# A change to a kernel

A Trainium2 kernel in raw Bass. Each change is traced through the code before it is run; then its result is given, and at the end why.

## The inputs

The reference program's inputs, by name, type and shape:

~~~text
x: float32 [1354, 256]
adj: float32 [1354, 1354]
L0_gnn_W: float32 [256, 256]
L0_gnn_a: float32 [512, 1]
L0_gnn_wtrans: float32 [512, 256]
L0_ffn_ln_scale: float32 [256]
L0_ffn_ln_bias: float32 [256]
L0_ffn_shared_in_w: float32 [1024, 256]
L0_ffn_shared_out_w: float32 [256, 512]
L0_ffn_shared_out_b: float32 [256]
L0_ffn_expert_in_w: float32 [1024, 256]
L0_ffn_expert_out_weight: float32 [8, 256, 512]
L0_ffn_expert_out_bias: float32 [8, 256]
L0_ffn_group_gate_w: float32 [2, 256]
L0_ffn_expert_gate_w: float32 [8, 256]
L0_ffn_group_bias: float32 [2]
L0_ffn_expert_bias: float32 [8]
~~~

## The kernel

This version passes the check below. Parts that the changes do not touch are left out, as marked.

~~~python
from contextlib import ExitStack
import concourse.bass as bass
from concourse import mybir
P = 128
F32 = mybir.dt.float32
F16 = mybir.dt.float16
BF16 = mybir.dt.bfloat16
ALU = mybir.AluOpType
ACT = mybir.ActivationFunctionType
AX_X = mybir.AxisListType.X
BIG = 1e30
NO_NEIGHBOUR = -1e29
# ... lines 13 to 15 left out
X_SCALE = 2.0 ** 5
W_SCALE = 2.0 ** 8
V_SCALE = 2.0 ** 6
P_LOG_SCALE = 9.010913347279288
H_SCALE = 2.0 ** 4
CNT_SCALE = 2.0 ** 6
# ... lines 22 to 24 left out
SWIGLU_STEPS = 2
def gnn_moe_kernel(nc, x, adj, gat_w, gat_a, wtrans, ln_pair, sh_in, sh_out, sh_out_b,
                   ex_in, ex_out, ex_out_b, group_gate, expert_gate, group_bias, expert_bias, out):
    N, C = x.shape
    T = -(-N // P)
    NP = T * P
    LAST = N - (T - 1) * P
    KC = C // P
    H = sh_out.shape[0]
    KH = H // P
    E = ex_out.shape[1]
    G = group_gate.shape[1]
    EG = E // G
    VW = C + 1
    ROWS = 7
    UNITS = [(0, 4), (4, 4), (8, T - 8)]
    NU = len(UNITS)
# ... lines 42 to 45 left out
    X_PARTS = [(0, 2), (2, 6), (6, T - 1)]
    NORM_PARTS = [(0, 4), (4, 8), (8, T)]
    assert C == 256 and KH == 4 and E == 8 and T == 11 and LAST > 64
    with ExitStack() as ctx:
        def sb(name, shape, dt=F32):
            return ctx.enter_context(nc.sbuf_tensor(name, shape, dt))
        def sem(name):
            return ctx.enter_context(nc.semaphore(name))
# ... lines 54 to 56 left out
        v_hi = sb("v_hi", [P, T, 2, VW + 1], F16)
        v_lo = sb("v_lo", [P, T, 2, C], F16)
# ... lines 59 to 68 left out
        bias_rows = sb("bias_rows", [E + 1, C])
        bias_hi = sb("bias_hi", [E + 1, C], F16)
        bias_lo = sb("bias_lo", [E + 1, C], F16)
        mean_hi = sb("mean_hi", [ROWS, 2, VW + 1], F16)
        mean_lo = sb("mean_lo", [ROWS, 2, C], F16)
        ident_b = sb("ident_b", [P, P], BF16)
        ident_h = sb("ident_h", [P, P], F16)
        ident_f = sb("ident_f", [P, P])
# ... lines 77 to 90 left out
        mrow = sb("mrow", [ROWS, 2, P], BF16)
# ... lines 92 to 126 left out
        inp = early(T * C).rearrange("p (t c) -> p t c", c=C)
        inp_hi = sb("inp_hi", [P, KC, NP], F16)
        inp_lo = sb("inp_lo", [P, KC, NP], F16)
        wt_hi = sb("wt_hi", [P, 2 * KC, C], F16)
        wt_lo = sb("wt_lo", [P, 2 * KC, C], F16)
        gw_sb = early(KC * C).rearrange("p (k c) -> p k c", c=C)
        ga_sb = early(2 * C).rearrange("p (k c) -> p k c", c=C)
        wa_out = early(C)
        row_sum = sb("row_sum", [P, 2, KC])
        row_mean = sb("row_mean", [P, KC])
        summed = early(NP // 2).bitcast(F16)
        mean_x = sb("mean_x", [P, 2, KC, ROWS], F16)
# ... lines 139 to 144 left out
        norm0 = sb("norm0", [P, 2, T])
        t_rest = sb("t_rest", [P, 2, T])
        mean_f = sb("mean_f", [ROWS, 2, C])
        psum = ctx.enter_context(nc.psum_tensor("psum", [P, 8, 512], F32))
        q_ps = [psum[:, 0, :], psum[:, 1, :]]
        acc_ps = [psum[:, 2, :], psum[:, 3, :]]
# ... lines 151 to 160 stand in the diff
        cnt_ps = f_ps[2].bitcast(F16)
        x_in = [sem(f"x_in{i}") for i in range(len(X_PARTS) + 1)]
        gat_in = sem("gat_in")
        small_in = sem("small_in")
        staged = [sem(f"staged{n}") for n in range(STAGES)]
        x_pad = sem("x_pad")
        consts = sem("consts")
# ... lines 168 to 174 left out
        inp_h = sem("inp_h")
        normed0 = sem("normed0")
        rows_done = sem("rows_done")
        inp_l = sem("inp_l")
        t_mm = sem("t_mm")
        s_mm = sem("s_mm")
        sums_ready = sem("sums_ready")
        row_mean_done = sem("row_mean_done")
# ... lines 183 to 187 left out
        vl_done = sem("vl_done")
        t_rows_tr = sem("t_rows_tr")
        t_rows_done = sem("t_rows_done")
        mean_mm = sem("mean_mm")
        mean_done = sem("mean_done")
# ... lines 193 to 196 left out
        bias_done = sem("bias_done")
# ... lines 198 to 202 left out
        mrow_tr = sem("mrow_tr")
        mrow_ready = sem("mrow_ready")
# ... lines 205 to 242 left out
        def after(eng, s, n):
            if not isinstance(n, int) or n > 0:
                eng.wait_ge(s, n)
        def hold():
            nc.vector.memset(carrier[:, :], 0.0)
        class Chain:
            def __init__(self, eng, s, per_tile):
                self.eng, self.s, self.per_tile = eng, s, per_tile
            def tile(self, t):
                self.t, self.k = t, 0
            def link(self, ins):
                self.k += 1
                ins.then_inc(self.s, 1)
                self.eng.wait_ge(self.s, self.t * self.per_tile + self.k)
            def done(self):
                assert self.k == self.per_tile, (self.s, self.k)
        def weight_list():
# ... lines 260 to 263 left out
            lst.append((sh_out.rearrange("(k p) c -> p k c", p=P), so_hi[:, :, :], so_lo[:, :, :]))
            for half in range(2):
                for k in range(KH):
                    e = slice(half * E // 2, (half + 1) * E // 2)
                    c = slice(half * E // 2 * C, (half + 1) * E // 2 * C)
# ... lines 269 to 275 stand in the diff
                eng.wait_ge(w_lo_pool, BY_POOL.index(n) + 1)
            else:
                eng.wait_ge(w_lo, BY_ACT_DVE.index(n) + 1)
        def stage_view(n, like):
            v = stage[:, n % STAGES, :]
# ... lines 281 to 287 left out
        def _(sp):
            for n, (a, b) in enumerate(X_PARTS):
                sp.dma_start(xall[:, a:b, :], x[a * P:b * P, :].rearrange("(t p) c -> p t c", p=P)).then_inc(x_in[n], 16)
            sp.wait_ge(x_pad, 1)
            for row, part, n in TAIL:
                sp.dma_start(xall[part:part + n, T - 1, :], x[row:row + n, :]).then_inc(x_in[-1], 16)
# ... lines 294 to 335 left out
        def _(pool):
            nc.gpsimd.memset(xall[:, T - 1, :], 0.0).then_inc(x_pad, 1)
            steps = [0]
            def link(ins):
                steps[0] += 1
                ins.then_inc(pool_chain, 1)
                pool.wait_ge(pool_chain, steps[0])
# ... lines 343 to 370 left out
            def rstd(t):
                pool.wait_ge(stats1, t + 1)
                nc.gpsimd.tensor_tensor(mv[:, 3:4], mv[:, 2:3], neg_half[:, 0:1], ALU.pow).then_inc(rstd1, 1)
            def weight_split(n):
# ... lines 375 to 380 left out
                nc.gpsimd.tensor_scalar(st, st, W_SCALE, 1.0, ALU.mult, ALU.mult).then_inc(w_pool_chain, 1)
                pool.wait_ge(w_pool_chain, k + 2)
                nc.gpsimd.tensor_tensor(flat_free(lo), st, flat_free(hi), ALU.subtract).then_inc(w_lo_pool, 1)
            def lows(t, u):
                w = UNITS[u][1] * P
                pool.wait_ge(phi_done, NU * t + u + 1)
                nc.gpsimd.tensor_tensor(p_lo[:, u, :, 0:w], prob[:, u % 2, :, 0:w], p_hi[:, u, :, 0:w], ALU.subtract).then_inc(plo_done, 1)
            def flat_low(t):
                pool.wait_ge(flat_h, t + 1)
                nc.gpsimd.tensor_tensor(flat_lo[:, :, :], flat[:, :, :], flat_hi[:, :, :], ALU.subtract).then_inc(flat_l, 1)
            def hid_low(t, w):
                pool.wait_ge(hhi_done[w], t + 1)
                nc.gpsimd.tensor_tensor(h_lo[:, w, :, :], hid[:, :].rearrange("p (k n) -> p k n", k=KH),
                                        h_hi[:, w, :, :], ALU.subtract).then_inc(hlo_done[w], 1)
            def tile(t, attn, ffn):
                f = t - 1
                if ffn:
                    flat_low(f)
                if attn:
                    lows(t, 0)
                    lows(t, 1)
                if ffn:
                    hid_low(f, 0)
                if attn:
                    lows(t, 2)
                if ffn:
# ... lines 407 to 415 stand in the diff
            tile(T, False, True)
        @block.scalar
        def _(act):
            def weight_hi(n):
                src, hi, _ = weights[n]
                act.wait_ge(staged[n % STAGES], 16 * (n // STAGES + 1))
                nc.scalar.activation(flat_free(hi), stage[:, n % STAGES, :], ACT.Copy, scale=W_SCALE).then_inc(w_hi, 1)
            def normalise(t):
                act.wait_ge(normed0, t + 1)
                nc.scalar.activation(inp[:, t, :], xall[:, t, :], ACT.Identity, bias=norm0[:, 1, t:t + 1],
# ... lines 426 to 432 stand in the diff
                if t >= 1:
                    inp_high(t - 1)
# ... lines 435 to 454 stand in the diff
                for j in range(j0, j1):
                    nc.scalar.activation(ramp[:, j, :], s_row[:, i], ACT.Relu, bias=t_ramp[:, j:j + 1], scale=1.0 - SLOPE).then_inc(ramp_ready, 1)
            def exps(t, u):
                w = UNITS[u][1] * P
                for s in range(2):
                    act.wait_ge(z_done[s], NU * t + u + 1)
                pr = prob[:, u % 2, :, 0:w]
                nc.scalar.activation(pr, pr, ACT.Exp).then_inc(exp_done, 1)
            def highs(t, u):
                w = UNITS[u][1] * P
                act.wait_ge(exp_done, NU * t + u + 1)
                after(act, att_done, NU * (t - 1) + u + 1)
                nc.scalar.activation(p_hi[:, u, :, 0:w], prob[:, u % 2, :, 0:w], ACT.Copy).then_inc(phi_done, 1)
            def mrow_copy(t):
                act.wait_ge(mrow_tr, t + 1)
                nc.scalar.activation(mrow[:, :, :], mrow_ps[0:ROWS, 0:2 * P].rearrange("p (s n) -> p s n", s=2), ACT.Copy).then_inc(mrow_ready, 1)
            def elu_part(t):
                act.wait_ge(new_neg, t + 1)
                nc.scalar.activation(elu[:, :], elu[:, :], ACT.Exp).then_inc(elu_exp, 1)
            def flat_part(t):
                act.wait_ge(flat_tr, t + 1)
                ps = f_ps[0][:, 0:KC * P].rearrange("p (k n) -> p k n", k=KC)
                after(act, flat_l, t)
                for k in range(KC):
                    nc.scalar.activation(flat[:, k, :], ps[:, k, :], ACT.Identity, bias=lnsb[:, 1, k:k + 1],
                                         scale=lnsb[:, 0, k:k + 1]).then_inc(flat_f, 1)
                act.wait_ge(flat_f, KC * (t + 1))
                nc.scalar.activation(flat_hi[:, :, :], flat[:, :, :], ACT.Copy).then_inc(flat_h, 1)
            def tanhs(t, w):
                act.wait_ge(in_mm[w], t + 1)
                nc.scalar.activation(gact[:, :], f_ps[2 - 2 * w], ACT.Tanh, scale=0.5 / (X_SCALE * W_SCALE)).then_inc(tanh_done[w], 1)
            def hid_high(t, w):
                act.wait_ge(hid_done[w], t + 1)
                after(act, *((so_mm, t) if w == 0 else (pair_mm, NPAIR * t)))
                nc.scalar.activation(h_hi[:, w, :, :], hid[:, :].rearrange("p (k n) -> p k n", k=KH), ACT.Copy).then_inc(hhi_done[w], 1)
            def route_exp(t):
                act.wait_ge(negmax, t + 1)
                nc.scalar.activation(e8[:, :], z8[:, :], ACT.Exp, bias=route[:, 0:1], accum_out=route[:, 1:2]).then_inc(e8_done, 1)
# ... lines 493 to 536 stand in the diff
            ramps(0, 0, 4)
            v_high(4)
            ramps(0, 4, 8)
            v_high(5)
            ramps(0, 8, T)
            v_high(6)
            act.wait_ge(t_rows_tr, 1)
            nc.scalar.activation(t_rows[:, :, :], t_rows_ps[0:6, 0:NP].rearrange("p (t n) -> p t n", n=P), ACT.Copy).then_inc(t_rows_done, 1)
# ... lines 545 to 562 stand in the diff
            def link(ins):
                steps[0] += 1
                ins.then_inc(start_chain, 1)
                dve.wait_ge(start_chain, steps[0])
            def weight_lo(n):
                _, hi, lo = weights[n]
                dve.wait_ge(w_hi, BY_ACT_DVE.index(n) + 1)
                nc.vector.scalar_tensor_tensor(out=flat_free(lo), in0=stage[:, n % STAGES, :], scalar=W_SCALE, in1=flat_free(hi),
                                               op0=ALU.mult, op1=ALU.subtract).then_inc(w_lo, 1)
            def statistics(a, b):
                for t in range(a, b):
                    link(nc.vector.bn_stats(bn0[:, t, :], xall[:, t, :]))
                    nc.vector.bn_aggr(mv0[:, t, :], bn0[:, t, :]).then_inc(stats0, 1)
            def norms(part):
                a, b = NORM_PARTS[part]
                dve.wait_ge(rstd0, part + 1)
                link(nc.vector.tensor_scalar(norm0[:, 0, a:b], rs0[:, a:b], X_SCALE, None, ALU.mult))
                nc.vector.scalar_tensor_tensor(out=norm0[:, 1, a:b], in0=mv0[:, a:b, 0], scalar=-1.0, in1=norm0[:, 0, a:b],
# ... lines 581 to 613 stand in the diff
                dve.wait_ge(st_cols_ready, 1)
                nc.vector.tensor_scalar(st_col[:, :, :], st_cols_ps.rearrange("p (t s) -> p t s", s=2), 1.0 / (X_SCALE * W_SCALE),
                                        None, ALU.mult).then_inc(tcols, 1)
                dve.wait_ge(tcols, 1)
                nc.vector.tensor_scalar(t_ramp[:, :], st_col[:, :, 1], 1.0 - SLOPE, None, ALU.mult).then_inc(tcols, 1)
                nc.vector.tensor_scalar(slope_s[:, :], st_col[:, :, 0], -SLOPE, None, ALU.mult)
                r, q = t_rest[:, 0, :], t_rest[:, 1, :]
                link(nc.vector.tensor_scalar(r, st_col[:, :, 1], SLOPE, None, ALU.mult))
                link(nc.vector.tensor_copy(t_parts[:, :, 3], r))
                link(nc.vector.tensor_tensor(q, r, t_parts[:, :, 3], ALU.subtract))
                link(nc.vector.tensor_copy(t_parts[:, :, 4], q))
                nc.vector.tensor_tensor(t_parts[:, :, 5], q, t_parts[:, :, 4], ALU.subtract).then_inc(tcols, 1)
            prep = Chain(dve, prep_chain, PREP_STEPS)
            def column(cols, t):
                return cols[:, t:t + 1] if isinstance(t, int) else cols[:, bass.ds(t, 1)]
            def prepare_mask(t, last=False):
                prep.tile(t)
                dve.wait_ge(adj_in, (T + 1) * 16 if last else (t + 1) * 16)
                after(dve, q_ready[1], NU * t)
                nc.vector.tensor_scalar(madj[:, 0:N], adj_sb[:, :], 0.0, -BIG, ALU.is_le, ALU.mult).then_inc(madj_ready, 1)
                dve.wait_ge(madj_ready, t + 1)
            top, neg_bottom = stat[:, 8:9], stat[:, 9:10]
            def prepare_max(s):
                hold()
                prep.link(nc.vector.tensor_tensor_reduce(out=ttr_out[:, :], in0=madj[:, 0:N], in1=t_row[:, 0:N], scale=1.0,
                                                         scalar=-2 * BIG, op0=(ALU.add, ALU.subtract)[s], op1=ALU.max,
                                                         accum_out=(top, neg_bottom)[s]))
            def prepare_shift(t):
# ... lines 642 to 660 left out
            def scores(t, u):
# ... lines 662 to 671 left out
            def tail_start(t):
# ... lines 673 to 684 left out
            def tail_middle(t):
                dve.wait_ge(elu_exp, t + 1)
                tails.link(nc.vector.scalar_tensor_tensor(out=x1[:, :], in0=elu[:, :], scalar=-1.0, in1=x1[:, :], op0=ALU.add, op1=ALU.add))
                tails.link(nc.vector.bn_stats(bn[:, :], x1[:, :]))
                hold()
                tails.link(nc.vector.bn_aggr(mv[:, 0:2], bn[:, :]))
                nc.vector.tensor_scalar(mv[:, 2:3], mv[:, 1:2], 1.0 + EPS, EPS * EPS, ALU.mult, ALU.add).then_inc(stats1, 1)
            def tail_end(t):
                dve.wait_ge(rstd1, t + 1)
                after(dve, flat_tr, t)
                nc.vector.tensor_scalar(y[:, :], x1[:, :], mv[:, 0:1], mv[:, 3:4], ALU.subtract, ALU.mult).then_inc(y_ready, 1)
                tails.done()
            gates_c = Chain(dve, gate_chain, GATE_STEPS)
            def gate(t):
# ... lines 699 to 705 left out
                for g in range(G):
                    e = slice(g * EG, (g + 1) * EG)
                    ins = nc.vector.tensor_scalar(z8[:, e], gl[:, G + g * EG:G + (g + 1) * EG], pen[:, g:g + 1], None, ALU.add)
# ... lines 709 to 726 left out
                nc.vector.tensor_scalar(comb[:, :], comb[:, :], route[:, 4:5], 1.0 / (H_SCALE * W_SCALE), ALU.mult, ALU.mult).then_inc(comb_ready, 1)
                gates_c.done()
            swi = Chain(dve, swiglu_chain, SWIGLU_STEPS)
            def swiglu(t, w):
                if w == 0:
                    swi.tile(t)
                a, b = f_ps[2 - 2 * w], f_ps[3 - 2 * w]
                dve.wait_ge(tanh_done[w], t + 1)
                swi.link(nc.vector.scalar_tensor_tensor(out=gact[:, :], in0=gact[:, :], scalar=1.0, in1=a, op0=ALU.add, op1=ALU.mult))
                after(dve, hlo_done[1 - w], t + w)
                nc.vector.scalar_tensor_tensor(out=hid[:, :], in0=b, scalar=0.5 * H_SCALE / (X_SCALE * W_SCALE) ** 2, in1=gact[:, :],
                                               op0=ALU.mult, op1=ALU.mult).then_inc(hid_done[w], 1)
            def add_shared(t):
                dve.wait_ge(so_mm, t + 1)
                after(dve, out_stored, 16 * t)
                nc.vector.scalar_tensor_tensor(out=acc_o[:, :], in0=f_ps[3][:, 0:C], scalar=1.0 / (H_SCALE * W_SCALE), in1=x1[:, :],
                                               op0=ALU.mult, op1=ALU.add).then_inc(so_used, 1)
            def add_pair(t, p):
# ... lines 745 to 748 left out
                else:
                    dve.wait_ge(pair_used, NPAIR * t + p)
                dve.wait_ge(pair_mm, NPAIR * t + p + 1)
                nc.vector.scalar_tensor_tensor(out=acc_o[:, :], in0=bank[:, 0:C], scalar=comb[:, 2 * p:2 * p + 1],
                                               in1=acc_o[:, :], op0=ALU.mult, op1=ALU.add).then_inc(half_added, 1)
# ... lines 754 to 821 stand in the diff
            v_low(0)
            prepare_max(1)
            v_low(1)
# ... lines 825 to 846 stand in the diff
            mm = nc.tensor.matmul
            pe.wait_ge(consts, 1)
# ... lines 849 to 858 stand in the diff
                for n, (k, h, x) in enumerate(parts):
                    ins = mm(st_cols_ps[:, 2 * t:2 * t + 2], lhsT=x[:, k, t * P:(t + 1) * P], rhs=wa_parts[:, h, k, :],
                             start=(n == 0), stop=(n == len(parts) - 1))
                return ins
            def st_row(row_ps, s, c, tiles):
                n0, n1 = c * 512, min((c + 1) * 512, NP)
                pe.wait_ge(inp_l, tiles)
# ... lines 866 to 908 stand in the diff
                ins.then_inc(mean_mm, 1)
            def mrow_part(t):
                pe.wait_ge(mcol_ready, t + 1)
                for s in range(2):
                    ins = nc.tensor.transpose(mrow_ps[0:ROWS, s * P:(s + 1) * P], mcol[:, s, :], ident_b[:, :])
                ins.then_inc(mrow_tr, 1)
            def shifts(t, u):
                j0, n = UNITS[u]
                pe.wait_ge(mrow_ready, t + 1)
                for s in range(2):
                    after(pe, z_done[s], NU * t + u)
                    for j in range(n):
                        o = q_ps[s][:, j * P:(j + 1) * P]
                        mm(o, lhsT=t_rows[:, j0 + j, :], rhs=mrow[0:6, s, :], start=True, stop=False)
                        ins = mm(o, lhsT=madj[:, (j0 + j) * P:(j0 + j + 1) * P], rhs=ident_b[:, :], start=False, stop=True)
                    ins.then_inc(q_ready[s], 1)
            def attend(t, u):
                j0, n = UNITS[u]
                pe.wait_ge(plo_done, NU * t + u + 1)
                if u == 0:
                    after(pe, acc_used, t)
                for s in range(2):
                    for j in range(n):
# ... lines 932 to 934 left out
                        ins = mm(acc_ps[s][:, 0:VW], lhsT=p_lo[:, u, s, i], rhs=v_hi[:, j0 + j, s, 0:VW], start=False, stop=False)
                    if u == NU - 1:
                        mm(acc_ps[s][:, 0:C], lhsT=mrow[:, s, :], rhs=mean_lo[:, s, :], start=False, stop=False)
                        ins = mm(acc_ps[s][:, 0:VW], lhsT=mrow[:, s, :], rhs=mean_hi[:, s, 0:VW], start=False, stop=True)
                ins.then_inc(att_done, 1)
            def flat_transposes(t):
                pe.wait_ge(y_ready, t + 1)
                after(pe, pair_used, NPAIR * (t - 1) + 1)
                for k in range(KC):
                    ins = nc.tensor.transpose(f_ps[0][:, k * P:(k + 1) * P], y[:, k * P:(k + 1) * P], ident_f[:, :])
                ins.then_inc(flat_tr, 1)
            def gate_logits(t):
                pe.wait_ge(flat_f, KC * (t + 1))
                for k in range(KC):
                    ins = mm(logit_ps, lhsT=flat[:, k, :], rhs=gates[:, k, :], start=(k == 0), stop=(k == KC - 1))
                ins.then_inc(logits, 1)
            def hidden(t, w):
                pe.wait_ge(flat_l, t + 1)
                for half in range(2):
# ... lines 954 to 960 left out
                    for c in range(KH):
                        cols = slice(half * H + c * P, half * H + (c + 1) * P)
                        terms = [(a, b, k) for k in range(KC) for a, b in ((in_hi, flat_hi), (in_hi, flat_lo), (in_lo, flat_hi))]
                        for n, (a, b, k) in enumerate(terms):
                            ins = mm(bank[:, c * P:(c + 1) * P], lhsT=a[:, w, k, cols], rhs=b[:, k, :], start=(n == 0), stop=(n == len(terms) - 1))
                ins.then_inc(in_mm[w], 1)
            def counts(t):
                pe.wait_ge(cnt_ready, t + 1)
                pe.wait_ge(hid_done[0], t + 1)
                nc.tensor.transpose(cnt_ps[0:E + 1, 0:P], cnt[:, 0:E + 1], ident_h[:, :]).then_inc(cnt_tr, 1)
            def shared_out(t):
                pe.wait_ge(hlo_done[0], t + 1)
                pe.wait_ge(cnt_copied, t + 1)
                o = f_ps[3][:, 0:C]
                for k in range(KH):
                    mm(o, lhsT=h_hi[:, 0, k, :], rhs=so_hi[:, k, :], start=(k == 0), stop=False)
                    mm(o, lhsT=h_hi[:, 0, k, :], rhs=so_lo[:, k, :], start=False, stop=False)
                    mm(o, lhsT=h_lo[:, 0, k, :], rhs=so_hi[:, k, :], start=False, stop=False)
                mm(o, lhsT=cnt_t[:, :], rhs=bias_lo[:, :], start=False, stop=False)
                mm(o, lhsT=cnt_t[:, :], rhs=bias_hi[:, :], start=False, stop=True).then_inc(so_mm, 1)
            def expert_pair(t, p):
                pe.wait_ge(hlo_done[1], t + 1)
                if p == 1:
                    pe.wait_ge(cnt_copied, t + 1)
                if p == 2:
                    pe.wait_ge(so_used, t + 1)
                bank = f_ps[PAIR_BANK[p]]
                cols = slice(2 * p * C, (2 * p + 2) * C)
                for k in range(KH):
                    mm(bank, lhsT=h_hi[:, 1, k, :], rhs=ew[:, 0, k, cols], start=(k == 0), stop=False)
# ... lines 991 to 1057 stand in the diff
            ins.then_inc(t_rows_tr, 1)
            for j in range(5, 9):
                v_tile(j)
# ... lines 1061 to 1072 stand in the diff
    import concourse.bacc as bacc
    from concourse.bass_utils import run_bass_kernel_spmd
    def arr(name):
        return np.asarray(inputs[name])
    laid = {
        "x": arr("x"),
# ... lines 1079 to 1103 left out
~~~

## The check

Each version is built for the chip and then run in the instruction-level simulator with its race detector on. The run must end, and the outputs must be finite and agree with the reference within bounds. A version can fail by a data race, a semaphore race, a deadlock, NaN or inf, wrong values, a read of memory that it has not written, or a refusal by the build. The simulator fills memory that was never written with NaN and refuses most reads of bytes that still belong to an earlier tile. The race detector takes semaphore waits and drains, with what follows from them, as order. Queue order serves between TensorE's matmuls and transposes, except in the row-tile case below; on another engine it does not order a compute instruction's write after an earlier compute instruction's read, whatever the distance. It also counts as data races, when nothing orders them, two engines on one PSUM bank and 32-partition quadrant, reads included; two matmuls from different row tiles of one tiling mode into one bank and quadrant; and two Pool instructions in which different Q7 cores both read or both write the same 16 partitions, the cores being counted from each operand's start partition. A wait on an engine's compute instruction covers its earlier compute instructions. Most reads of SBUF or PSUM bytes last written under another tensor's name are refused, padding included.

## Change 1, to the kernel above

~~~diff
--- before.py
+++ after.py
@@ -151,10 +151,10 @@
         f_ps = [psum[:, 4 + i, :] for i in range(4)]
         s_ps = psum[:, 2:5, :].rearrange("p b n -> p (b n)")
         t_ps = psum[:, 5:8, :].rearrange("p b n -> p (b n)")
-        tr_ps = [psum[:, n, 0:KC * P] for n in (0, 3, 4, 7)]
+        tr_ps = [psum[:, n, 0:KC * P] for n in (0, 3, 4, 7, 6)]
         st_cols_ps = psum[:, 1, 0:2 * T]
-        v_ps = [psum[:, n, :] for n in (6, 7, 4)]
-        mean_ps = v_ps[T % 3][0:ROWS, :]
+        v_ps = [psum[:, n, :] for n in (0, 6, 7, 4)]
+        mean_ps = v_ps[T % 4][0:ROWS, :]
         mrow_ps = f_ps[1].bitcast(BF16)
         t_rows_ps = psum[:, 2:4, :].rearrange("p b n -> p (b n)").bitcast(BF16)
         logit_ps = f_ps[0][:, C:C + G + E]
@@ -269,7 +269,7 @@
                     lst.append((ex_out[k * P:(k + 1) * P, e, :], ew[:, 0, k, c], ew[:, 1, k, c]))
             return lst
         weights = weight_list()
-        BY_POOL = [2, 4, 6, 8, 10, 12]
+        BY_POOL = [2, 3, 4, 5, 8, 10, 12]
         BY_ACT_DVE = [n for n in range(len(weights)) if n not in BY_POOL]
         def low_done(eng, n):
             if n in BY_POOL:
@@ -407,9 +407,12 @@
                     hid_low(f, 1)
                 if attn:
                     rstd(t)
-            for n in BY_POOL:
+            for n in BY_POOL[:-1]:
                 weight_split(n)
-            tile(0, True, False)
+            for u in range(NU):
+                lows(0, u)
+            weight_split(BY_POOL[-1])
+            rstd(0)
             tile(1, True, True)
             with pool.Fori(2, T) as t:
                 tile(t, True, True)
@@ -426,7 +429,7 @@
                                      scale=norm0[:, 0, t:t + 1]).then_inc(inp_ready, 1)
             def inp_high(t):
                 act.wait_ge(inp_tr, t + 1)
-                nc.scalar.activation(inp_hi[:, :, t * P:(t + 1) * P], tr_ps[t % 4].rearrange("p (k n) -> p k n", k=KC),
+                nc.scalar.activation(inp_hi[:, :, t * P:(t + 1) * P], tr_ps[t % 5].rearrange("p (k n) -> p k n", k=KC),
                                      ACT.Copy).then_inc(inp_h, 1)
             for t in range(T):
                 normalise(t)
@@ -435,20 +438,20 @@
                 if t == 6:
                     weight_hi(0)
             inp_high(T - 1)
-            act.wait_ge(inp_l, T)
-            for k in range(KC):
-                for h, part in enumerate((inp_hi, inp_lo)):
-                    n = KC * k + h
-                    after(act, sums_ready, n)
-                    nc.scalar.activation(summed[:, :], part[:, k, :], ACT.Copy, accum_out=row_sum[:, h, k:k + 1]).then_inc(sums_ready, 1)
+            def row_sums(h, k):
+                n = KC * h + k
+                after(act, sums_ready, n)
+                nc.scalar.activation(summed[:, :], (inp_hi, inp_lo)[h][:, k, :], ACT.Copy, accum_out=row_sum[:, h, k:k + 1]).then_inc(sums_ready, 1)
             weight_hi(1)
+            act.wait_ge(inp_h, T)
+            row_sums(0, 0)
             act.wait_ge(t_mm, 1)
             nc.scalar.activation(t_row[:, 0:N], t_ps[:, 0:N], ACT.Copy, scale=1.0 / (X_SCALE * W_SCALE)).then_inc(rows_done, 1)
             act.wait_ge(s_mm, 1)
             nc.scalar.activation(s_row[:, :], s_ps[:, 0:NP], ACT.Copy, scale=1.0 / (X_SCALE * W_SCALE)).then_inc(rows_done, 1)
             def v_high(j):
                 act.wait_ge(v_mm, j + 1)
-                nc.scalar.activation(v_hi[:, j, :, 0:C], v_ps[j % 3].rearrange("p (s c) -> p s c", s=2), ACT.Copy,
+                nc.scalar.activation(v_hi[:, j, :, 0:C], v_ps[j % 4].rearrange("p (s c) -> p s c", s=2), ACT.Copy,
                                      scale=V_SCALE / (X_SCALE * W_SCALE)).then_inc(vh_done, 1)
             def ramps(t, j0=0, j1=T):
                 i = slice(t * P, (t + 1) * P) if isinstance(t, int) else bass.ds(t * P, P)
@@ -493,44 +496,53 @@
             def cnt_copy(t):
                 act.wait_ge(cnt_tr, t + 1)
                 nc.scalar.activation(cnt_t[:, :], cnt_ps[0:E + 1, 0:P], ACT.Copy).then_inc(cnt_copied, 1)
-            def tile(t, attn, ffn, more):
+            def first_tile():
+                exps(0, 0)
+                highs(0, 0)
+                exps(0, 1)
+                highs(0, 1)
+                act.wait_ge(mean_done, 1)
+                nc.scalar.activation(mean_hi[:, :, 0:C], mean_f[:, :, :], ACT.Copy).then_inc(mean_done, 1)
+                weight_hi(9)
+                exps(0, 2)
+                highs(0, 2)
+                ramps(1)
+                mrow_copy(1)
+                weight_hi(11)
+                elu_part(0)
+                act.wait_ge(small_in, 7 * 16)
+                nc.scalar.activation(bias_hi[:, :], bias_rows[:, :], ACT.Copy, scale=H_SCALE * W_SCALE / CNT_SCALE).then_inc(bias_done, 1)
+            def tile(t, attn, more):
                 f = t - 1
-                if ffn:
-                    flat_part(f)
+                flat_part(f)
                 if attn:
                     exps(t, 0)
                     highs(t, 0)
                     exps(t, 1)
                     highs(t, 1)
-                if not ffn:
-                    weight_hi(7)
-                if not ffn:
-                    act.wait_ge(mean_done, 1)
-                    nc.scalar.activation(mean_hi[:, :, 0:C], mean_f[:, :, :], ACT.Copy).then_inc(mean_done, 1)
-                if ffn:
-                    route_exp(f)
-                    tanhs(f, 0)
-                    hid_high(f, 0)
+                if isinstance(t, int) and t == 1:
+                    weight_hi(13)
+                route_exp(f)
+                tanhs(f, 0)
+                hid_high(f, 0)
                 if attn:
                     exps(t, 2)
                     highs(t, 2)
-                if not ffn:
-                    weight_hi(9)
-                    weight_hi(11)
-                    weight_hi(13)
-                if ffn:
-                    tanhs(f, 1)
-                    cnt_copy(f)
-                    hid_high(f, 1)
+                tanhs(f, 1)
+                cnt_copy(f)
+                hid_high(f, 1)
                 if more:
                     ramps(t + 1)
                     mrow_copy(t + 1)
                 if attn:
                     elu_part(t)
             v_high(0)
+            row_sums(0, 1)
             v_high(1)
-            weight_hi(3)
+            act.wait_ge(inp_l, T)
+            row_sums(1, 0)
             v_high(2)
+            row_sums(1, 1)
             v_high(3)
             act.wait_ge(tcols, 2)
             act.wait_ge(rows_done, 2)
@@ -545,18 +557,17 @@
             v_high(7)
             v_high(8)
             mrow_copy(0)
-            weight_hi(5)
+            weight_hi(6)
             v_high(9)
+            weight_hi(7)
             v_high(10)
-            act.wait_ge(small_in, 7 * 16)
-            nc.scalar.activation(bias_hi[:, :], bias_rows[:, :], ACT.Copy, scale=H_SCALE * W_SCALE / CNT_SCALE).then_inc(bias_done, 1)
-            tile(0, True, False, True)
+            first_tile()
             act.wait_ge(ln_scaled, 1)
-            tile(1, True, True, True)
+            tile(1, True, True)
             with act.Fori(2, T - 1) as t:
-                tile(t, True, True, True)
-            tile(T - 1, True, True, False)
-            tile(T, False, True, False)
+                tile(t, True, True)
+            tile(T - 1, True, False)
+            tile(T, False, False)
         @block.vector
         def _(dve):
             steps = [0]
@@ -581,33 +592,37 @@
                                                op0=ALU.mult, op1=ALU.mult).then_inc(normed0, b - a)
             def inp_low(t):
                 dve.wait_ge(inp_h, t + 1)
-                nc.vector.tensor_tensor(inp_lo[:, :, t * P:(t + 1) * P], tr_ps[t % 4].rearrange("p (k n) -> p k n", k=KC),
+                nc.vector.tensor_tensor(inp_lo[:, :, t * P:(t + 1) * P], tr_ps[t % 5].rearrange("p (k n) -> p k n", k=KC),
                                         inp_hi[:, :, t * P:(t + 1) * P], ALU.subtract).then_inc(inp_l, 1)
             dve.wait_ge(x_in[0], 16)
             statistics(0, 2)
             dve.wait_ge(x_in[1], 16)
-            statistics(2, 6)
+            statistics(2, 5)
             norms(0)
-            dve.wait_ge(x_in[2], 16)
-            statistics(6, 8)
+            statistics(5, 6)
             dve.wait_ge(gat_in, 32)
             for k in range(KC):
                 for s in range(2):
                     link(nc.vector.tensor_tensor_reduce(out=wa_out[:, :], in0=gw_sb[:, k, :], in1=ga_sb[:, s, :], scale=W_SCALE,
                                                         scalar=0.0, op0=ALU.mult, op1=ALU.add, accum_out=wa[:, k, s:s + 1]))
-            norms(1)
-            inp_low(0)
-            statistics(8, T - 1)
-            dve.wait_ge(x_in[3], 32)
-            statistics(T - 1, T)
             link(nc.vector.tensor_copy(wa_parts[:, 0, :, :], wa[:, :, :]))
             link(nc.vector.tensor_tensor(wa_parts[:, 1, :, :], wa[:, :, :], wa_parts[:, 0, :, :], ALU.subtract))
             for h in range(2):
                 for k in range(KC):
                     ins = nc.vector.tensor_copy(wa_rep[:, h, k, :, :], wa_parts[:, h, k, :].unsqueeze(2).broadcast_to((P, 2, P)))
             ins.then_inc(wa_ready, 1)
+            dve.wait_ge(x_in[2], 16)
+            statistics(6, 8)
+            inp_low(0)
+            inp_low(1)
+            norms(1)
+            statistics(8, T - 1)
+            dve.wait_ge(x_in[3], 32)
+            statistics(T - 1, T)
+            inp_low(2)
+            inp_low(3)
             norms(2)
-            for t in range(1, T):
+            for t in range(4, T):
                 inp_low(t)
             weight_lo(0)
             def columns():
@@ -754,68 +769,40 @@
                 dve.wait_ge(half_added, NPAIR * t + p + 1)
                 nc.vector.scalar_tensor_tensor(out=acc_o[:, :], in0=bank[:, C:2 * C], scalar=comb[:, 2 * p + 1:2 * p + 2],
                                                in1=acc_o[:, :], op0=ALU.mult, op1=ALU.add).then_inc(pair_used, 1)
-            def tile(t, attn, ffn, more, last_next=False):
+            def tile(t, attn, more, last_next=False):
                 f = t - 1
                 if attn:
                     scores(t, 0)
-                if not (isinstance(t, int) and t < 2):
+                if not (isinstance(t, int) and t == 1):
                     add_pair(f - 1, 3)
-                if not ffn:
-                    v_low(T - 1)
                 if attn:
                     scores(t, 1)
                 if isinstance(t, int) and t == 1:
                     weight_lo(13)
-                if not ffn:
-                    dve.wait_ge(mean_mm, 1)
-                    nc.vector.tensor_scalar(mean_f[:, :, :], mean_ps.rearrange("p (s c) -> p s c", s=2), V_SCALE / (X_SCALE * W_SCALE),
-                                            None, ALU.mult).then_inc(mean_done, 1)
-                    weight_lo(7)
-                if ffn:
-                    gate(f)
-                    swiglu(f, 0)
+                gate(f)
+                swiglu(f, 0)
                 if attn:
                     scores(t, 2)
-                    if not ffn:
-                        dve.wait_ge(mean_done, 2)
-                        nc.vector.tensor_tensor(mean_lo[:, :, :], mean_f[:, :, :], mean_hi[:, :, 0:C], ALU.subtract).then_inc(mean_done, 1)
-                if ffn:
-                    swiglu(f, 1)
-                    swi.done()
-                if not ffn:
-                    weight_lo(9)
+                swiglu(f, 1)
+                swi.done()
                 if more:
                     prepare(t + 1, last_next)
-                if not ffn:
-                    weight_lo(11)
-                if ffn:
-                    add_shared(f)
+                add_shared(f)
                 if attn:
                     tail_start(t)
-                if ffn:
-                    add_pair(f, 0)
+                add_pair(f, 0)
                 if attn:
                     tail_middle(t)
-                if ffn:
-                    add_pair(f, 1)
+                add_pair(f, 1)
                 if attn:
                     tail_end(t)
-                if ffn:
-                    add_pair(f, 2)
+                add_pair(f, 2)
             def v_low(j):
                 dve.wait_ge(vh_done, j + 1)
-                nc.vector.scalar_tensor_tensor(out=v_lo[:, j, :, :], in0=v_ps[j % 3].rearrange("p (s c) -> p s c", s=2),
+                nc.vector.scalar_tensor_tensor(out=v_lo[:, j, :, :], in0=v_ps[j % 4].rearrange("p (s c) -> p s c", s=2),
                                                scalar=V_SCALE / (X_SCALE * W_SCALE), in1=v_hi[:, j, :, 0:C],
                                                op0=ALU.mult, op1=ALU.subtract).then_inc(vl_done, 1)
             prepare_mask(0)
-            dve.wait_ge(sums_ready, 2 * KC)
-            dve.wait_ge(consts, 1)
-            link(nc.vector.tensor_tensor(row_mean[:, :], row_sum[:, 0, :], row_sum[:, 1, :], ALU.add))
-            nc.vector.tensor_scalar(row_mean[:, :], row_mean[:, :], 1.0 / N, None, ALU.mult).then_inc(row_mean_done, 1)
-            dve.wait_ge(row_mean_done, 1)
-            nc.vector.tensor_copy(mean_x[:, 0, :, ROWS - 1], row_mean[:, :]).then_inc(row_mean_done, 1)
-            dve.wait_ge(row_mean_done, 2)
-            nc.vector.tensor_tensor(mean_x[:, 1, :, ROWS - 1], row_mean[:, :], mean_x[:, 0, :, ROWS - 1], ALU.subtract).then_inc(row_mean_done, 1)
             weight_lo(1)
             dve.wait_ge(rows_done, 1)
             prepare_max(0)
@@ -825,22 +812,45 @@
             columns()
             v_low(2)
             prepare_shift(0)
+            dve.wait_ge(sums_ready, 2 * KC)
+            link(nc.vector.tensor_tensor(row_mean[:, :], row_sum[:, 0, :], row_sum[:, 1, :], ALU.add))
+            nc.vector.tensor_scalar(row_mean[:, :], row_mean[:, :], 1.0 / N, None, ALU.mult).then_inc(row_mean_done, 1)
+            dve.wait_ge(row_mean_done, 1)
+            nc.vector.tensor_copy(mean_x[:, 0, :, ROWS - 1], row_mean[:, :]).then_inc(row_mean_done, 1)
+            dve.wait_ge(row_mean_done, 2)
+            nc.vector.tensor_tensor(mean_x[:, 1, :, ROWS - 1], row_mean[:, :], mean_x[:, 0, :, ROWS - 1], ALU.subtract).then_inc(row_mean_done, 1)
             for j in range(3, T - 1):
                 v_low(j)
-                if j == 4:
-                    weight_lo(3)
+            weight_lo(6)
+            scores(0, 0)
+            v_low(T - 1)
+            scores(0, 1)
+            dve.wait_ge(mean_mm, 1)
+            nc.vector.tensor_scalar(mean_f[:, :, :], mean_ps.rearrange("p (s c) -> p s c", s=2), V_SCALE / (X_SCALE * W_SCALE),
+                                    None, ALU.mult).then_inc(mean_done, 1)
+            prepare_mask(1)
+            prepare_max(0)
+            scores(0, 2)
+            prepare_max(1)
+            dve.wait_ge(mean_done, 2)
+            nc.vector.tensor_tensor(mean_lo[:, :, :], mean_f[:, :, :], mean_hi[:, :, 0:C], ALU.subtract).then_inc(mean_done, 1)
+            prepare_shift(1)
+            tail_start(0)
+            weight_lo(7)
+            tail_middle(0)
+            weight_lo(9)
+            tail_end(0)
             dve.wait_ge(bias_done, 1)
             nc.vector.tensor_scalar(lnsb[:, :, :], lnsb[:, :, :], X_SCALE, None, ALU.mult).then_inc(ln_scaled, 1)
             nc.vector.scalar_tensor_tensor(out=bias_lo[:, :], in0=bias_rows[:, :], scalar=H_SCALE * W_SCALE / CNT_SCALE, in1=bias_hi[:, :],
                                            op0=ALU.mult, op1=ALU.subtract).then_inc(bias_done, 1)
-            weight_lo(5)
-            tile(0, True, False, True)
-            tile(1, True, True, True)
+            weight_lo(11)
+            tile(1, True, True)
             with dve.Fori(2, T - 2) as t:
-                tile(t, True, True, True)
-            tile(T - 2, True, True, True, last_next=True)
-            tile(T - 1, True, True, False)
-            tile(T, False, True, False)
+                tile(t, True, True)
+            tile(T - 2, True, True, last_next=True)
+            tile(T - 1, True, False)
+            tile(T, False, False)
             add_pair(T - 1, 3)
         @block.tensor
         def _(pe):
@@ -849,10 +859,10 @@
             parts = [(k, h, x) for k in range(KC) for h, x in ((0, inp_hi), (0, inp_lo), (1, inp_hi))]
             def inp_transpose(t):
                 pe.wait_ge(inp_ready, t + 1)
-                if t >= 4:
-                    pe.wait_ge(inp_l, t - 3)
+                if t >= 5:
+                    pe.wait_ge(inp_l, t - 4)
                 for k in range(KC):
-                    ins = nc.tensor.transpose(tr_ps[t % 4][:, k * P:(k + 1) * P], inp[:, t, k * P:(k + 1) * P], ident_f[:, :])
+                    ins = nc.tensor.transpose(tr_ps[t % 5][:, k * P:(k + 1) * P], inp[:, t, k * P:(k + 1) * P], ident_f[:, :])
                 ins.then_inc(inp_tr, 1)
             def st_cols(t):
                 pe.wait_ge(inp_l, t + 1)
@@ -866,43 +876,40 @@
                 for n, (k, h, x) in enumerate(parts):
                     ins = mm(row_ps[:, n0:n1], lhsT=wa_rep[:, h, k, s, :], rhs=x[:, k, n0:n1], start=(n == 0), stop=(n == len(parts) - 1))
                 return ins
-            for t in range(5):
+            for t in range(4):
                 inp_transpose(t)
             pe.wait_ge(wa_ready, 1)
             st_cols(0)
+            st_cols(1)
+            inp_transpose(4)
+            st_cols(2)
             inp_transpose(5)
-            st_cols(1)
-            st_cols(2)
+            st_cols(3)
             inp_transpose(6)
             st_row(t_ps, 1, 0, 4)
             inp_transpose(7)
+            inp_transpose(8)
             st_row(s_ps, 0, 0, 4)
-            inp_transpose(8)
-            st_cols(3)
-            st_cols(4)
             inp_transpose(9)
-            st_cols(5)
-            st_cols(6)
             inp_transpose(10)
-            st_row(t_ps, 1, 1, 8)
-            st_cols(7)
-            st_row(s_ps, 0, 1, 10)
-            st_cols(8)
-            st_cols(9)
+            for t in range(4, 10):
+                st_cols(t)
+            st_row(t_ps, 1, 1, 10)
             st_cols(10).then_inc(st_cols_ready, 1)
             st_row(t_ps, 1, 2, T).then_inc(t_mm, 1)
+            st_row(s_ps, 0, 1, T)
             st_row(s_ps, 0, 2, T).then_inc(s_mm, 1)
             def v_tile(j):
-                if j >= 3:
-                    pe.wait_ge(vl_done, j - 2)
+                if j >= 4:
+                    pe.wait_ge(vl_done, j - 3)
                 terms = [(a, b, k) for k in range(KC) for a, b in ((inp_hi, wt_hi), (inp_hi, wt_lo), (inp_lo, wt_hi))]
                 for n, (a, b, k) in enumerate(terms):
-                    ins = mm(v_ps[j % 3], lhsT=a[:, k, j * P:(j + 1) * P], rhs=b[:, k:k + KC + 1:KC, :],
+                    ins = mm(v_ps[j % 4], lhsT=a[:, k, j * P:(j + 1) * P], rhs=b[:, k:k + KC + 1:KC, :],
                              start=(n == 0), stop=(n == len(terms) - 1))
                 ins.then_inc(v_mm, 1)
             def mean_of_v():
                 pe.wait_ge(row_mean_done, 3)
-                pe.wait_ge(vl_done, T - 2)
+                pe.wait_ge(vl_done, T - 3)
                 terms = [(h, b, k) for k in range(KC) for h, b in ((0, wt_hi), (0, wt_lo), (1, wt_hi))]
                 for n, (h, b, k) in enumerate(terms):
                     ins = mm(mean_ps, lhsT=mean_x[:, h, k, :], rhs=b[:, k:k + KC + 1:KC, :], start=(n == 0), stop=(n == len(terms) - 1))
@@ -991,67 +998,52 @@
                     mm(bank, lhsT=h_hi[:, 1, k, :], rhs=ew[:, 1, k, cols], start=False, stop=False)
                     ins = mm(bank, lhsT=h_lo[:, 1, k, :], rhs=ew[:, 0, k, cols], start=False, stop=(k == KH - 1))
                 ins.then_inc(pair_mm, 1)
-            def tile(t, attn, ffn, more, first_ffn=False):
+            def tile(t, attn, more):
                 f = t - 1
+                first_ffn = isinstance(t, int) and t == 1
                 if attn:
                     shifts(t, 0)
-                if ffn:
-                    flat_transposes(f)
-                if not (isinstance(t, int) and t < 2):
+                flat_transposes(f)
+                if not first_ffn:
                     if attn:
                         pe.wait_ge(mrow_ready, t + 1)
                     expert_pair(f - 1, 3)
-                if not ffn:
-                    v_tile(T - 1)
                 if attn:
                     shifts(t, 1)
-                if not ffn:
-                    mean_of_v()
                 if first_ffn:
                     low_done(pe, 1)
-                    low_done(pe, 2)
-                if ffn:
-                    gate_logits(f)
-                    hidden(f, 0)
-                if attn:
-                    if not ffn:
-                        pe.wait_ge(vl_done, T)
+                    low_done(pe, 4)
+                gate_logits(f)
+                hidden(f, 0)
+                if attn:
                     attend(t, 0)
                     shifts(t, 2)
-                if first_ffn:
-                    low_done(pe, 3)
-                    low_done(pe, 4)
-                if ffn:
-                    hidden(f, 1)
-                    counts(f)
+                hidden(f, 1)
+                counts(f)
                 if attn:
                     attend(t, 1)
                 if first_ffn:
                     low_done(pe, 5)
                     pe.wait_ge(bias_done, 2)
-                if ffn:
-                    shared_out(f)
-                if attn:
-                    if not ffn:
-                        pe.wait_ge(mean_done, 3)
+                shared_out(f)
+                if attn:
                     attend(t, 2)
                 if first_ffn:
                     low_done(pe, BY_ACT_DVE[-1])
                     low_done(pe, BY_POOL[-1])
-                if ffn:
-                    expert_pair(f, 0)
+                expert_pair(f, 0)
                 if more:
                     mrow_part(t + 1)
-                if ffn:
-                    expert_pair(f, 1)
-                    expert_pair(f, 2)
+                expert_pair(f, 1)
+                expert_pair(f, 2)
             low_done(pe, 0)
+            v_tile(0)
             pe.wait_ge(rows_done, 1)
-            v_tile(0)
             v_tile(1)
+            v_tile(2)
             pe.wait_ge(rows_done, 2)
-            for j in range(2, 5):
-                v_tile(j)
+            v_tile(3)
+            v_tile(4)
             pe.wait_ge(tcols, 3)
             for j in range(T):
                 ins = nc.tensor.transpose(t_rows_ps[0:6, j * P:(j + 1) * P], t_parts[:, j, :], ident_b[:, :])
@@ -1061,12 +1053,23 @@
             mrow_part(0)
             v_tile(9)
             pe.wait_ge(t_rows_done, 1)
-            tile(0, True, False, True)
-            tile(1, True, True, True, first_ffn=True)
+            pe.wait_ge(vl_done, 9)
+            shifts(0, 0)
+            v_tile(T - 1)
+            shifts(0, 1)
+            mean_of_v()
+            shifts(0, 2)
+            pe.wait_ge(vl_done, T)
+            attend(0, 0)
+            attend(0, 1)
+            pe.wait_ge(mean_done, 3)
+            attend(0, 2)
+            mrow_part(1)
+            tile(1, True, True)
             with pe.Fori(2, T - 1) as t:
-                tile(t, True, True, True)
-            tile(T - 1, True, True, False)
-            tile(T, False, True, False)
+                tile(t, True, True)
+            tile(T - 1, True, False)
+            tile(T, False, False)
             expert_pair(T - 1, 3)
 def kernel(**inputs):
     import numpy as np
~~~

### Trace

**1. The hunks.**
- PSUM: `tr_ps` has five banks (0, 3, 4, 7, 6), `v_ps` four (0, 6, 7, 4), and `mean_ps` is `v_ps[T % 4]`, 11 % 4 = 3, bank 4.
- `BY_POOL` becomes [2, 3, 4, 5, 8, 10, 12], so `BY_ACT_DVE` is [0, 1, 6, 7, 9, 11, 13].
- Pool: six splits, three `lows(0, u)`, split 12, `rstd(0)`.
- ScalarE: `row_sums` split up and spread, `first_tile` added, `weight_hi` calls moved.
- VectorE: start reordered, row mean moved, one `consts` wait dropped, tile 0 unrolled with tile 1's preparation inside it.
- TensorE: start reordered, waits `t - 4`, `j - 3`, `T - 3`, tile 0 unrolled, low-part waits thinned.

**2. Input transposes.** Tiles 0, 5, 10 use bank 0; 1, 6 bank 3; 2, 7 bank 4; 3, 8 bank 7; 4, 9 bank 6. Tile 5 waits `inp_l` 1 (tile 0), and tile 10 waits 6 (tile 5): the previous occupant each time. `inp_low` waits `inp_h`, so ScalarE's read is covered too. Do the rows overwrite a live transpose? Chunk 1 of `t_ps` is bank 6, last held by tile 9; `st_row(t_ps, 1, 1, 10)` waits for ten lows, which includes tile 9. Chunk 2 of `t_ps` (bank 7) and chunks 1 and 2 of `s_ps` (banks 3, 4) wait for 11. Chunk 0 of each is bank 5 or 2, outside the ring. Taken alone, the old bound of 8 would have been too small for bank 6, and it was raised.

**3. Does the start order stall?** `norms(0)` now follows `statistics(2, 5)`, five statistics for a part of four. `normed0` = 4 releases `normalise(0..3)` and `inp_high(0..2)`. VectorE needs `inp_h` 2 for `inp_low(1)`, then gives `norms(1)`. TensorE waits `wa_ready`, raised before `inp_low(0)`, then `st_cols(0)` and `st_cols(1)` need only `inp_l` 2. Transpose 4 needs `norms(1)`, already reachable. `inp_low(3)` needs `inp_high(3)`, which follows `normalise(4)`: also released by `norms(1)`. Transpose 8 needs `norms(2)`, after `inp_low(3)`, whose input is transpose 3. No circle there.

**4. V banks.** `v_tile(0)` writes bank 0 before `rows_done`. Bank 0 is in neither `t_ps` nor `s_ps`; `low_done(pe, 0)` follows all `inp_low` on VectorE, covering tile 10's reads. `v_tile(1)` and `v_tile(2)` (banks 6, 7) follow `rows_done` 1, the T copy. `v_tile(3)` in bank 4 follows `rows_done` 2, the S copy. `v_tile(4)` waits `vl_done` 1; `v_tile(10)` waits 7, tile 6 of bank 7. Mean takes bank 4 after tile 7: `vl_done` T - 3 = 8. `shifts(0, 0)` takes bank 0 after tile 8: `pe.wait_ge(vl_done, 9)`. Bank 1's column read precedes `tcols` 3. `flat_transposes(0)` reuses bank 4 after `y_ready`, later than VectorE's `mean_f` read. `hidden(0, 0)` takes banks 6 and 7 after `vl_done` T. All covered.

**5. Row mean.** `n = KC * h + k` gives 0, 1, 2, 3 in issue order (0,0), (0,1), (1,0), (1,1). High sums follow `inp_h` T, low sums `inp_l` T. VectorE waits `sums_ready` 4 after `v_low(2)`, and ScalarE raises the fourth after `v_high(2)`, needing only `v_mm` 3. VectorE's `consts` wait is gone: can Pool's fill of `mean_x` race with its column write? TensorE waits `consts` first; its `v_mm` reaches ScalarE before the fourth sum, and that reaches VectorE. The order follows transitively. The layout behind `early` is left out, so `summed`'s overlay cannot be judged.

**6. Weight counts.** ScalarE issues 0, 1, 6, 7, 9, 11, 13; VectorE lows are 0, 1, 6, 7, 9, 11, 13: the same order as the indices. Pool's order equals `BY_POOL`. In `hidden`, `low_done(pe, 4)` asks three Pool lows, covering 2, 3 and 4; weight 1 is asked separately. `low_done(pe, 5)` asks four. Weights 13 and 12 ask seven each. The dropped wait for 3 is implied.

**7. Can staging deadlock?** `STAGES` and the loading queue are left out. With a refill of n after low n - 4, Pool's split 10 needs low 6, issued on VectorE before `scores(0, 0)`. `weight_hi(9)` before `exps(0, 2)` needs low 5, on Pool. `weight_hi(11)` needs low 7, after `tail_start(0)`, and `elu_part(0)` follows it while VectorE has already left `tail_start`. Split 12 needs low 8. `weight_hi(13)` in tile 1 needs low 9. Each dependency points backward. Whether adjacency tile 1 sits behind a weight refill on its queue is not printed; `prepare_mask(1)` now precedes low 7.

**8. Tile 0 across engines.** `prepare_mask(1)` waits `q_ready[1]` 3, raised by `shifts(0, 2)`, which needs `z_done` 2 from `scores(0, 1)`, already issued. So overwriting `madj` is ordered after its last reader. VectorE's `mean_mm` comes from `mean_of_v`, which needs `row_mean_done` 3 and `vl_done` 8. ScalarE writes `mean_hi` after `mean_done` 1; VectorE's `mean_lo` waits 2; `attend(0, 2)` waits 3. `highs(0, 2)` needs `scores(0, 2)`, which does not need attend. Pool's lows need nothing from VectorE's tail. `mrow_part(1)` follows the last use of `mrow` in `attend(0, 2)`, and `mrow_copy(1)` waits for it.

**9. Small inputs.** VectorE formerly waited `bias_done` before tile 0; now `tail_start(0)` and `tail_middle(0)` precede it. Seven loads fit seven names: `ln_pair`, two output biases, two gates, two gate biases. The printed part of the tail reads only `x1`, `elu` and statistics; `lnsb` is scaled after `bias_done` 1, and ScalarE reads it after `ln_scaled`. `gate_logits` waits `flat_f`, which is after that. `tail_start`'s body is left out.

**10. Tile 1 on.** The tile bodies keep their order with the `not ffn` branches removed; `first_ffn` is a Python test, false inside `Fori`. `rstd(0)` follows split 12; `tail_end(0)` waits for it, and split 12 needs nothing from `tail_end`.

**11. Weighing.** No printed line breaks an order or a count. The riskiest new access is the write of chunk 1 of `t_ps` into bank 6, which the wait for 10 lows closes; next is the reuse of bank 0 by `shifts(0, 0)`, closed by `vl_done` 9. The residue is a deadlock through unprinted load order. The forecast is a pass.

Verdict before the run: it passes the check (chance of passing: 75 in 100).

### Result

The version passed the check.

## Why change 1 passed

A near version failed with a data race:

~~~text
RaceCondition: Single-core race (core 0)
WRITE(mrow) without proper synchronization with prior op READ(mrow) which is PE instruction #314, but this WRITE is only synchronized with PE instructions through #303.
Prior Instruction I-1979 :  PE Matmult out=[dt.float32@psum_set+1024:[[4096, 128], [1, 257]]] in=[dt.float16@mean_hi_set:[[516, 7], [1, 257]], dt.bfloat16@mrow_set:[[256, 7], [1, 128]]] start_tensor_calc=False stop_tensor_calc=True tile_size=(32, 128) tile_position=(0, 0) 
[cut]
~~~

From that version to this one:

~~~diff
--- before.py
+++ after.py
@@ -1063,7 +1063,7 @@
             attend(0, 0)
             attend(0, 1)
-            mrow_part(1)
             pe.wait_ge(mean_done, 3)
             attend(0, 2)
+            mrow_part(1)
             tile(1, True, True)
             with pe.Fori(2, T - 1) as t:
~~~

The tightest place is `mrow`, a single buffer now refilled for tile 1 inside the unrolled start. `attend(0, 2)` reads it as `lhsT=mrow[:, s, :]` against `mean_lo` and `mean_hi`. `mrow_copy(1)` on ScalarE overwrites it after only `act.wait_ge(mrow_tr, t + 1)`, and `mrow_tr` is raised by the transposes in `mrow_part(1)`.

So the position of `mrow_part(1)` on TensorE is the whole protection. A wait on an engine's compute instruction covers its earlier compute instructions (the check's rule), and the PSUM page says matmuls complete in program order. In this version `mrow_part(1)` follows `attend(0, 2)`, so its increment covers those reads.

In the near version it stood before `pe.wait_ge(mean_done, 3)` and `attend(0, 2)`. The message fits: the prior read is a matmul of `mrow` with `mean_hi`, PE instruction #314, while the write is synchronized only through #303. The message does not print the writer; it is likely the activation in `mrow_copy(1)`. The only difference between the versions is that one moved line.

On a chip. No chip run of this version is shown, and a pass in the simulator leaves that open.

The trace in hindsight. The forecast was right. Step 8 decided it: "`mrow_part(1)` follows the last use of `mrow` in `attend(0, 2)`, and `mrow_copy(1)` waits for it" is the ordering the near version lacks. Step 11 nonetheless ranked bank 6 and bank 0 as riskiest and left `mrow` out.

Step 7's "`weight_hi(11)` needs low 7, after `tail_start(0)`, and `elu_part(0)` follows it while VectorE has already left `tail_start`" has the printed order right, but rests on a four-slot refill that the trace only assumes, since `STAGES` is left out. Step 6 misplaces one wait: `low_done(pe, 4)` stands in `tile`, before `gate_logits`, not in `hidden`; its counts are right. The pass settles the deadlock doubt in step 7, the `summed` overlay in step 5 and the `tail_start` body in step 9, all of which rested on left-out lines.

To carry over. When a software-pipelined tile is unrolled and the next tile's preparation is placed among its matmuls, check that the TensorE compute instruction whose semaphore releases the refill of a single buffer is, or stands after, the last matmul that reads that buffer.
